# A change to a kernel

A Trainium2 kernel in Tile. Each change is traced through the code before it is run; then its result is given, and at the end why.

## The inputs

From the reference program:

~~~python
kernel_name = 'mk_conv_preact_d2_conv_nchw256_329d81'
~~~

The reference program's inputs, by name, type and shape:

~~~text
x: float32 [4, 256, 48, 48]
L0_conv_conv_w: float32 [256, 256, 3, 3]
L0_conv_conv_b: float32 [256]
L0_conv_bn_gamma: float32 [256]
L0_conv_bn_beta: float32 [256]
L0_conv_bn_mean: float32 [256]
L0_conv_bn_var: float32 [256]
L0_conv_qkv_w: float32 [768, 256]
L0_conv_qkv_b: float32 [768]
L0_conv_proj_w: float32 [256, 256]
L0_conv_proj_b: float32 [256]
L1_conv_W_cat: float32 [45, 256, 3, 3]
L1_conv_W_scale: float32 [256, 1536, 1, 1]
L1_conv_gamma: float32 [256]
L1_conv_beta: float32 [256]
~~~

## The kernel

This version passes the check below. Parts that the changes do not touch are left out, as marked.

~~~python
from contextlib import ExitStack
import concourse.bass as bass
import concourse.tile as tile
from concourse import mybir
from concourse.masks import make_identity
from concourse._compat import with_exitstack
F32 = mybir.dt.float32
F32R = mybir.dt.float32r
AF = mybir.ActivationFunctionType
ALU = mybir.AluOpType
AX = mybir.AxisListType
PSUM = bass.MemoryType.PSUM
B, C, HH, WW = 4, 256, 48, 48
N = HH * WW
P = 128
NH = C // P
HEADS = 8
D = C // HEADS
QS = float(D) ** -0.5
R = 8
CH = R * WW
NCK = N // CH
NT = N // P
TPC = CH // P
GSIZE = C // 32
DILATIONS = (1, 6, 12, 24, 36)
NG = 9 * len(DILATIONS)
EPS = 1e-5
PADW = WW + 2
QC = 512
SAFE = 60.0
DIRECT = (8,)
CATS = 4
PRODS = 5
CONV_B, BN_G, BN_B, BN_M, BN_V, Q_B, K_B, PROJ_B, G1, B1 = range(10)
NVEC = 10
# ... lines 37 to 49 left out
):
    nc = tc.nc
    const = ctx.enter_context(tc.tile_pool(name="const", bufs=1))
    small = ctx.enter_context(tc.tile_pool(name="small", bufs=2))
    vec = const.tile([P, NVEC, NH], F32, tag="vec", name="vec")
    nc.gpsimd.dma_start(out=vec, in_=vecs)
    ident = const.tile([P, P], F32, tag="ident", name="ident")
    make_identity(nc, ident)
    gsum = const.tile([P, P // GSIZE], F32, tag="gsum", name="gsum")
# ... lines 59 to 61 left out
    gmat = const.tile([P, P], F32, tag="gmat", name="gmat")
# ... lines 63 to 68 left out
    )
    def rstd_of(dst, var):
        nc.vector.tensor_scalar(dst, var, EPS, None, ALU.add)
        nc.scalar.activation(dst, dst, AF.Sqrt)
        nc.vector.reciprocal(dst, dst)
    def group_stats(t, psum_tile, pool, tag):
        st = pool.tile([P, NH, NCK, 6], F32, tag="gn_st", name=f"gn_st_{tag}")
        mv = pool.tile([P, NH, 2], F32, tag="gn_mv", name=f"gn_mv_{tag}")
        for h in range(NH):
            for c in range(NCK):
                nc.vector.bn_stats(st[:, h, c, :], t[:, h, c * CH : (c + 1) * CH])
            nc.vector.bn_aggr(mv[:, h, :], st[:, h].rearrange("p c s -> p (c s)"))
        return group_norm_of(mv, psum_tile, pool, tag)
    def group_norm_of(mv, psum_tile, pool, tag):
        mean = pool.tile([P, NH], F32, tag="gn_mean", name=f"gn_mean_{tag}")
        rstd = pool.tile([P, NH], F32, tag="gn_rstd", name=f"gn_rstd_{tag}")
# ... lines 85 to 87 left out
        d2 = pool.tile([P, NH], F32, tag="gn_d2", name=f"gn_d2_{tag}")
# ... lines 89 to 95 left out
    def normalized(pool, tag, name, t, mean, rstd):
        gn = pool.tile([P, NH, PADW * PADW], F32, tag=tag, name=name)
# ... lines 98 to 112 left out
    def window(gn, h, r0, dy, dx):
        return gn[:, h, 1 + r0 + dy : 1 + r0 + dy + R, 1 + dx : 1 + dx + WW]
    def conv_norm(pool, tag):
        bn_s = pool.tile([P, NH], F32, tag="bn_s", name=f"bn_s_{tag}")
        bn_t = pool.tile([P, NH], F32, tag="bn_t", name=f"bn_t_{tag}")
        rstd_of(bn_s, vec[:, BN_V, :])
        nc.vector.tensor_tensor(bn_s, bn_s, vec[:, BN_G, :], ALU.mult)
        nc.vector.tensor_tensor(bn_t, vec[:, CONV_B, :], vec[:, BN_M, :], ALU.subtract)
        nc.vector.tensor_tensor(bn_t, bn_t, bn_s, ALU.mult)
        nc.vector.tensor_tensor(bn_t, bn_t, vec[:, BN_B, :], ALU.add)
        return bn_s, bn_t
    def batch_norm_of(yst, pool, tag):
        ymv = pool.tile([P, NH, 2], F32, tag="ymv", name=f"ymv_{tag}")
        ysc = pool.tile([P, NH], F32, tag="ysc", name=f"ysc_{tag}")
        ysh = pool.tile([P, NH], F32, tag="ysh", name=f"ysh_{tag}")
        for o in range(NH):
            nc.vector.bn_aggr(ymv[:, o, :], yst[:, o].rearrange("p c s -> p (c s)"))
        rstd_of(ysc, ymv[:, :, 1])
        nc.vector.tensor_tensor(ysc, ysc, vec[:, G1, :], ALU.mult)
        nc.vector.tensor_tensor(ysh, ymv[:, :, 0], ysc, ALU.mult)
        nc.vector.tensor_tensor(ysh, vec[:, B1, :], ysh, ALU.subtract)
        return ysc, ysh
    def general():
# ... lines 136 to 138 left out
        with tc.tile_pool(name="g_x", bufs=1) as g_x, tc.tile_pool(
            name="g_s", bufs=2
        ) as g_s, tc.For_i(0, B, 1) as b:
            xt = g_x.tile([P, NH, N], F32, tag="gx", name="gx")
# ... lines 143 to 153 left out
            with tc.tile_pool(name="g_y", bufs=1) as g_y:
                yt = g_y.tile([P, NH, N], F32, tag="gy", name="gy")
                st = g_y.tile([P, NH, NCK, 6], F32, tag="gst", name="gst")
# ... lines 157 to 163 left out
        with tc.tile_pool(name="g_f", bufs=1) as g_f:
            st = g_f.tile([P, B, NH, NCK, 6], F32, tag="gst", name="gst_all")
            for b in range(B):
                nc.sync.dma_start(out=st[:, b], in_=st_d[b])
            sta = g_f.tile([P, NH, B * NCK, 6], F32, tag="gsta", name="gsta")
# ... lines 169 to 171 left out
            for b in range(B):
                yt = g_f.tile([P, NH, N], F32, tag="gy", name=f"gyf_{b}")
                xt = g_f.tile([P, NH, N], F32, tag="gx", name=f"gxf_{b}")
# ... lines 175 to 186 left out
    def general_layer0(xt, g_s):
        with tc.tile_pool(name="g_w0", bufs=1) as w0, tc.tile_pool(
            name="g_act0", bufs=1
        ) as act0, tc.tile_pool(name="g_work0", bufs=2) as work0, tc.tile_pool(
            name="g_ps_s", bufs=3, space=PSUM
        ) as ps_s, tc.tile_pool(name="g_ps_a", bufs=1, space=PSUM) as ps_a:
            wc = w0.tile([P, NH, 9, C], F32, tag="wc", name="g_wc")
            wqkv = w0.tile([P, NH, 3, C], F32, tag="wqkv", name="g_wqkv")
            wp = w0.tile([P, NH, C], F32, tag="wp", name="g_wp")
            vb = w0.tile([P, C], F32, tag="vb", name="g_vb")
# ... lines 197 to 200 left out
            ones = w0.tile([P, D], F32, tag="ones", name="g_ones")
            nc.vector.memset(ones, 1.0)
            neg = w0.tile([P, P], F32, tag="neg", name="g_neg")
            nc.vector.memset(neg, -1.0)
            bn_s, bn_t = conv_norm(w0, "g")
            def ps2(name):
                return ps_s.tile([P, 2, 512], F32, tag="s", name=name)
            mean, rstd = group_stats(xt, lambda: ps2("g_ps_st")[:, 0, :], g_s, "g0")
            gn = normalized(act0, "a", "g_gn", xt, mean, rstd)
            hid = act0.tile([P, NH, N], F32, tag="h", name="g_hid")
# ... lines 211 to 226 left out
            q = act0.tile([P, NH, PADW * PADW], F32, tag="a", name="g_q")
            k_ = act0.tile([P, NH, N], F32, tag="k", name="g_k")
            vT = act0.tile([P, NT, C], F32, tag="v", name="g_vT")
# ... lines 230 to 259 left out
            ao = act0.tile([P, NH, N], F32, tag="h", name="g_ao")
            for g in range(NH):
                for c in range(NCK):
                    cols = slice(c * CH, (c + 1) * CH)
                    mxp = work0.tile([P, TPC, 4, NCK], F32, tag="mxp", name=f"g_mxp_{g}_{c}")
                    mx = work0.tile([P, TPC, 4], F32, tag="mx", name=f"g_mx_{g}_{c}")
# ... lines 266 to 284 left out
                    mxb = work0.tile([P, TPC, P], F32, tag="mxb", name=f"g_mxb_{g}_{c}")
# ... lines 286 to 294 left out
                    mrow = work0.tile([P, CH], F32, tag="mrow", name=f"g_mrow_{g}_{c}")
                    nc.vector.tensor_copy(mrow, pt[:, 0, :CH])
                    num = ps_a.tile([P, 512], F32, tag="num", name=f"g_num_{g}_{c}")
                    den = ps_a.tile([P, 512], F32, tag="den", name=f"g_den_{g}_{c}")
                    for m in range(NT):
                        ps = []
                        for pair in range(2):
# ... lines 302 to 319 left out
                            p = work0.tile(
# ... lines 321 to 335 left out
                    rden = work0.tile([P, CH], F32, tag="rden", name=f"g_rden_{g}_{c}")
# ... lines 337 to 355 left out
    def general_layer1(xt, yt, st, g_s):
        with tc.tile_pool(name="g_w1", bufs=1) as w1, tc.tile_pool(
            name="g_work1", bufs=2
        ) as work1, tc.tile_pool(name="g_ps_1", bufs=1, space=PSUM) as ps_1:
            wcat = w1.tile([P, NH, 9, NG], F32, tag="wcat", name="g_wcat")
            wsc = w1.tile([P, (1 + len(DILATIONS)) * NH, C], F32, tag="wsc", name="g_wsc")
            nc.sync.dma_start(out=wcat, in_=cat_w)
            nc.sync.dma_start(out=wsc, in_=scale_w)
            def misc(name):
                return ps_1.tile([P, 512], F32, tag="misc", name=name, bufs=2)
# ... lines 366 to 368 left out
            for c in range(NCK):
# ... lines 370 to 380 left out
                lg = work1.tile([NG, CH], F32, tag="lw", name=f"g_lg_{c}")
# ... lines 382 to 388 left out
                mx = work1.tile([P, nb], F32, tag="mx1", name=f"g_mx1_{c}")
                nc.vector.tensor_reduce(mx, lt, AX.X, ALU.max)
                e = work1.tile([P, nb, 9], F32, tag="e1", name=f"g_e1_{c}")
# ... lines 392 to 395 left out
                sm = work1.tile([P, nb], F32, tag="sm1", name=f"g_sm1_{c}")
# ... lines 397 to 407 left out
                w = work1.tile([NG, CH], F32, tag="lw", name=f"g_w_{c}")
                nc.scalar.copy(w, pw[:NG, :CH])
                wv = w.rearrange("p (r w) -> p r w", w=WW)
                py = ps_1.tile([P, 2, 512], F32, tag="y", name=f"g_py_{c}")
                def mix(n, rhs):
                    for o in range(NH):
                        for i in range(NH):
                            nc.tensor.matmul(
                                py[:, o, :CH],
                                wsc[:, n * NH + i, o * P : (o + 1) * P],
                                rhs(i),
                                start=(n == 0 and i == 0),
                                stop=(n == len(DILATIONS) and i == NH - 1),
                            )
                mix(0, lambda i: window(gn, i, c * R, 0, 0))
                for n, d in enumerate(DILATIONS):
                    cat = work1.tile([P, NH, CH], F32, tag="cat", name=f"g_cat_{c}_{n}")
# ... lines 425 to 428 left out
                    for sy, sx in taps:
# ... lines 430 to 437 left out
                        pb = ps_1.tile([P, 512], F32, tag="w", name=f"g_wb_{c}_{k}", bufs=2)
# ... lines 439 to 455 left out
                        prod = work1.tile([P, NH, CH], F32, tag="prod", name=f"g_prod_{c}_{k}")
# ... lines 457 to 464 left out
    hsum = const.tile([P, P // D], F32, tag="hsum", name="hsum")
    nc.vector.tensor_reduce(hsum, ident.rearrange("p (g k) -> p g k", k=D), AX.X, ALU.add)
    hmat = const.tile([P, P], F32, tag="hmat", name="hmat")
# ... lines 468 to 471 left out
    bound = const.tile([P, B, NH], F32, tag="bound", name="bound")
    x1_d = tc.dram_tile([B, P, NH, N], F32, name="x1_d")
    y_d = tc.dram_tile([B, P, NH, N], F32, name="y_d")
    with tc.tile_pool(name="w", bufs=1) as wpool, tc.tile_pool(
        name="act", bufs=1
    ) as act, tc.manual_schedule():
        def image_of(src, b):
            return src[b].rearrange("(h p) r w -> p h (r w)", p=P)
        def keep(tag, name):
            return act.tile([P, NH, N], F32, tag=tag, name=name)
# ... lines 482 to 484 left out
        wc = wpool.tile([P, NH, 9, C], F32, tag="wc", name="wc")
        wqkv = wpool.tile([P, NH, 3, C], F32, tag="wqkv", name="wqkv")
        wp = wpool.tile([P, NH, C], F32, tag="wp", name="wp")
        vbc = wpool.tile([P, NH], F32, tag="vbc", name="vbc")
        wcat = wpool.tile([P, NH, 9, NG], F32, tag="wcat", name="wcat")
        wsc = wpool.tile([P, (1 + len(DILATIONS)) * NH, C], F32, tag="wsc", name="wsc")
# ... lines 491 to 494 left out
        nc.gpsimd.dma_start(out=vbc, in_=v_b.rearrange("(h p) -> p h", p=P))
        nc.gpsimd.dma_start(out=wcat, in_=cat_w)
        nc.gpsimd.dma_start(out=wsc, in_=scale_w)
        ones = wpool.tile([P, D], F32, tag="ones", name="ones")
        nc.gpsimd.memset(ones, 1.0)
        pick = wpool.tile([2 * NG, NG], F32R, tag="pick", name="pick")
        nc.vector.tensor_tensor(
            pick, ident[: 2 * NG, :NG], ident[: 2 * NG, NG : 2 * NG], ALU.add
        )
        lgs = [wpool.tile([P, CH], F32, tag=f"lg{j}", name=f"lg{j}") for j in range(2)]
        for lg in lgs:
            nc.gpsimd.memset(lg, 0.0)
        yst = wpool.tile([P, NH, B * NCK, 6], F32, tag="yst", name="yst")
        bn_s, bn_t = conv_norm(wpool, "f")
        pads = []
        for j in range(2):
            t = act.tile([P, NH, PADW * PADW], F32, tag=f"pad{j}", name=f"pad{j}")
# ... lines 512 to 518 left out
        def inside(t, h, r0=0, rows=HH):
            return t[:, h, 1 + r0 : 1 + r0 + rows, 1 : 1 + WW]
        def rows_of(t):
            return t.rearrange("p (r w) -> p r w", w=WW)
        def normalize(dst, src, mean, rstd, h):
            nc.vector.tensor_scalar(
                dst, src, mean[:, h : h + 1], rstd[:, h : h + 1], ALU.subtract, ALU.mult
            )
        class Norm:
            def __init__(self, tag, b):
                self.name = f"{tag}_{b}"
                self.st = small.tile([P, NH, NCK, 6], F32, tag=f"st{tag}", name=f"st{self.name}")
                self.mv = small.tile([P, NH, 2], F32, tag=f"mv{tag}", name=f"mv{self.name}")
            def part(self, h, c, t):
                nc.vector.bn_stats(self.st[:, h, c, :], t)
            def finish(self, psum_tile):
                mean = small.tile([P, NH], F32, tag="gmean", name=f"gmean_{self.name}")
                rstd = small.tile([P, NH], F32, tag="grstd", name=f"grstd_{self.name}")
                d2 = small.tile([P, NH], F32, tag="gd2", name=f"gd2_{self.name}")
# ... lines 538 to 548 left out
                pv = psum_tile(f"pv_{self.name}")
                nc.tensor.matmul(pv[:, :NH], gmat, d2, start=True, stop=True)
                rstd_of(rstd, pv[:, :NH])
                self.mean, self.rstd = mean, rstd
        MM = 27.0 / 16 * CH
        def conv_qkv(b, gn, psum_tile, q, k_, vT, after):
            hid = keep("h", f"hid_{b}")
            for c in range(NCK):
                for o in range(NH):
# ... lines 558 to 569 left out
                    nc.scalar.activation(
                        hid[:, o, c * CH : (c + 1) * CH], pc[:, :CH], AF.Relu,
                        bias=bn_t[:, o : o + 1], scale=bn_s[:, o : o + 1],
                    )
                    yield MM
            for c in range(NCK):
                cols = slice(c * CH, (c + 1) * CH)
                for g in range(NH):
                    for s, dst, bias in ((0, q, Q_B), (1, k_, K_B)):
# ... lines 579 to 587 left out
                        nc.scalar.activation(
                            dst[:, g, cols], pq[:, :CH], AF.Identity, bias=vec[:, bias, g : g + 1]
                        )
                        yield 2 * MM
            qm = small.tile([P, NH], F32, tag="qm", name=f"qm_{b}")
            km = small.tile([P, NH], F32, tag="km", name=f"km_{b}")
            for t in range(0, NT, 2):
                pv = psum_tile(f"pv_{b}_{t}").rearrange("p (s c) -> p s c", s=2)
                for s in range(2):
                    for i in range(NH):
# ... lines 598 to 603 left out
                        )
                nc.scalar.copy(vT[:, t : t + 2, :], pv)
                if t // 2 < 4:
                    dst, src, g = ((qm, q, 0), (qm, q, 1), (km, k_, 0), (km, k_, 1))[t // 2]
                    nc.vector.tensor_reduce(
                        dst[:, g : g + 1], src[:, g, :], AX.X, ALU.max, apply_absolute_value=True
                    )
                if t // 2 == 4:
                    nc.vector.tensor_tensor(qm, qm, km, ALU.mult)
                    nc.vector.tensor_scalar(qm, qm, QS, None, ALU.mult)
                yield 4 * MM * C / CH
            pb = psum_tile(f"pb_{b}")
            nc.tensor.matmul(pb[:, :NH], hmat, qm, start=True, stop=True)
            nc.vector.tensor_copy(bound[:, b, :], pb[:, :NH])
            after()
        CONV_QKV = MM * (NCK * NH * (18 + 4) + NT * 2 * C / CH)
        def attention(b, q, k_, vT, pools, spare, project):
            ps_s, ps_a, work0 = pools
            ao = keep("h", f"ao_{b}")
            units = [(g, q0) for q0 in range(0, N, QC) for g in range(NH)]
            heads = [slice(j * D, (j + 1) * D) for j in range(4)]
            def ps2(name):
                return ps_s.tile([P, 2, 512], F32, tag="s", name=name)
            def scores(u, m):
                g, q0 = units[u]
                n = min(QC, N - q0)
                ss = [ps2(f"se_{b}_{u}_{m}_{pair}") for pair in range(2)]
                for j, r in enumerate(heads):
                    nc.tensor.matmul(
                        ss[j // 2][:, j % 2, :n],
                        k_[r, g, m * P : (m + 1) * P],
                        q[r, g, q0 : q0 + n],
                        start=True,
                        stop=True,
                    )
                ps = []
                for pair in range(2):
                    p = work0.tile(
                        [P, 2, QC], F32, tag=f"p{pair}", name=f"p_{b}_{u}_{m}_{pair}", bufs=3
                    )
                    nc.scalar.activation(p[:, :, :n], ss[pair][:, :, :n], AF.Exp, scale=QS)
                    ps.append(p)
                return ps
            state = {}
            def weigh(u, m, ps):
                g, q0 = units[u]
                n = min(QC, N - q0)
                if m == 0:
                    state[u] = dict(
                        num=ps_a.tile([P, 512], F32, tag="num", name=f"num_{b}_{u}"),
                        acc=work0.tile([P, 4, QC], F32, tag="acc", name=f"acc_{b}_{u}"),
                    )
                st = state[u]
                for j, r in enumerate(heads):
                    nc.tensor.matmul(
                        st["num"][r, :n],
                        vT[:, m, g * P + j * D : g * P + (j + 1) * D],
                        ps[j // 2][:, j % 2, :n],
                        start=(m == 0),
                        stop=(m == NT - 1),
                    )
                if m in DIRECT:
                    if m == DIRECT[0]:
                        st["den"] = ps_a.tile([P, 512], F32, tag="den", name=f"den_{b}_{u}")
                    sums(u, [p[:, jj, :n] for p in ps for jj in range(2)], m == DIRECT[0], False)
                elif m == 0:
                    st["first"] = ps
                else:
                    for pair in range(2):
                        a = st["acc"][:, 2 * pair : 2 * pair + 2, :n]
                        other = st["first"][pair][:, :, :n] if m == 1 else a
                        nc.vector.tensor_tensor(a, other, ps[pair][:, :, :n], ALU.add)
                if m == NT - 1:
                    st["out"] = work0.tile([P, QC], F32, tag="out", name=f"no_{b}_{u}")
                    nc.vector.tensor_copy(st["out"][:, :n], st["num"][:, :n])
            def sums(u, rhs, start, stop):
                for j, r in enumerate(heads):
                    nc.tensor.matmul(state[u]["den"][r, : rhs[j].shape[1]], ones, rhs[j],
                                     start=start, stop=stop)
            def close(u):
                g, q0 = units[u]
                n = min(QC, N - q0)
                st = state[u]
                sums(u, [st["acc"][:, j, :n] for j in range(4)], False, True)
                t = work0.tile([P, QC], F32, tag="rden", name=f"rt_{b}_{u}", bufs=1)
                nc.vector.transpose(t[:, :n], st["den"][:, :n])
                rc = work0.tile([P, QC // D], F32, tag="rc", name=f"rc_{b}_{u}")
                nc.vector.reciprocal(
                    rc[:, : n // D], t[:, :n].rearrange("p (k d) -> p k d", d=D)[:, :, 0]
                )
                nc.vector.transpose(
                    t[:, :n].rearrange("p (k d) -> p k d", d=D),
                    rc[:, : n // D].unsqueeze(2).to_broadcast([P, n // D, D]),
                )
                nc.vector.tensor_tensor(
                    ao[:, g, q0 : q0 + n], st["out"][:, :n], t[:, :n], ALU.mult
                )
                state.pop(u)
            steps = [(u, m) for u in range(len(units)) for m in range(NT)]
            prev = None
            chunk = 0
            for i, (u, m) in enumerate(steps):
                ps = scores(u, m)
                if prev is not None:
                    weigh(*steps[i - 1], prev)
                prev = ps
                if m == 2 and u:
                    close(u - 1)
                if m == 6 and u % NH == 0:
                    while (chunk + 1) * CH <= units[u][1]:
                        project(chunk, ao, ps2(f"pp_{b}_{chunk}"))
                        chunk += 1
                if m > 4 and u > 1 and spare:
                    spare.pop(0)(ps_a)
            while spare:
                spare.pop(0)(ps_a)
            weigh(*steps[-1], prev)
            close(len(units) - 1)
            return ao, chunk
        def project(b, c, ao, pp, norm):
            t = pads[b % 2]
            for o in range(NH):
                for g in range(NH):
                    nc.tensor.matmul(
                        pp[:, o, :CH],
                        wp[:, g, o * P : (o + 1) * P],
                        ao[:, g, c * CH : (c + 1) * CH],
                        start=(g == 0),
                        stop=(g == NH - 1),
                    )
                x1 = inside(t, o, c * R, R)
                nc.vector.scalar_tensor_tensor(
                    out=x1, in0=rows_of(pp[:, o, :CH]), scalar=pbias[:, o : o + 1], in1=x1,
                    op0=ALU.add, op1=ALU.add,
                )
                norm.part(o, c, x1)
                nc.sync.dma_start(
                    out=rows_of(x1_d[b, :, o, c * CH : (c + 1) * CH]), in_=x1
                )
        def taps_of(c, n):
            d = DILATIONS[n]
            moves = [(0, 0)] + [
                (sy, sx) for sy in (-1, 0, 1) for sx in (-1, 0, 1) if sy or sx
            ]
            for sy, sx in moves:
                oy, ox = sy * d, sx * d
                y0, y1 = max(c * R, -oy), min(c * R + R, HH - oy)
                x0, x1 = max(0, -ox), min(WW, WW - ox)
                if y0 < y1 and x0 < x1:
                    yield 9 * n + 3 * (sy + 1) + sx + 1, oy, ox, y0, y1, x0, x1
        def spread(taps, own):
            rest = [(n, i) for n in taps if n not in own for i in range(len(taps[n]))]
            mine = [(n, i) for n in taps if n in own for i in range(len(taps[n]))]
            both = [((i + 0.5) / len(t), t[i]) for t in (rest, mine) for i in range(len(t))]
            return [t for _, t in sorted(both)]
        TAP_ELEMENTS = sum(
# ... lines 760 to 764 left out
        def dynamic_filters(b, ao, chunk, norm, other, pools):
# ... lines 766 to 768 left out
            def misc(name):
                return ps_m.tile([P, 512], F32, tag="misc", name=name)
            def run(ns):
                while ns > 0:
                    got = next(other, None)
                    if got is None:
                        return
                    spent[0] += got
                    ns -= got
            def weights(c):
                pg = misc(f"pg_{b}_{c}")
                for i in range(NH):
                    for k in range(9):
                        for s in range(2):
                            nc.tensor.matmul(
                                pg[64 * s : 64 * s + NG, :CH],
                                wcat[:, i, k, :],
                                window(gn, i, (c + s) * R, k // 3 - 1, k % 3 - 1),
                                start=(i == 0 and k == 0),
                                stop=(i == NH - 1 and k == 8),
                            )
                        yield MM
                lg = lgs[(c // 2) % 2]
                for s in range(2):
                    nc.scalar.copy(lg[64 * s : 64 * s + NG, :], pg[64 * s : 64 * s + NG, :CH])
                yield 0
                pt = misc(f"pt1_{b}_{c}")
# ... lines 796 to 801 left out
                e = work1.tile([P, 2 * TPC, NG], F32, tag="e1", name=f"e1_{b}_{c}", bufs=1)
# ... lines 803 to 805 left out
                mx = small.tile([P, nb], F32, tag="mx1", name=f"mx1_{b}_{c}")
# ... lines 807 to 814 left out
                sm = small.tile([P, nb], F32, tag="sm1", name=f"sm1_{b}_{c}")
# ... lines 816 to 821 left out
                parts = work1.tile(
                    [P, 2 * TPC, 2, NG], F32, tag="parts", name=f"parts_{b}_{c}", bufs=1
                )
                head = work1.tile([P, 2 * TPC, NG], F32R, tag="head", name=f"head_{b}_{c}", bufs=1)
                yield 0
                nc.vector.tensor_copy(head, e)
                nc.vector.tensor_copy(parts[:, :, 0, :], head.bitcast(F32))
                yield 0
                nc.vector.tensor_tensor(parts[:, :, 1, :], e, parts[:, :, 0, :], ALU.subtract)
                yield 0
                out = []
                for s in range(2):
# ... lines 834 to 840 left out
                    w = work1.tile([2 * NG, CH], F32R, tag="w", name=f"w_{b}_{c + s}", bufs=4)
                    nc.scalar.copy(w, pw[: 2 * NG, :CH])
                    out.append(w)
                    yield 0
                ready[c], ready[c + 1] = out
            ready = {}
            GUIDE = 2 * NCK // 2 * 9 * MM
            run(6000)
            while chunk < NCK:
                project(b, chunk, ao, ps_y.tile([P, 2, 512], F32, tag="y", name=f"pp_{b}_{chunk}"), norm)
                chunk += 1
            run(3000)
            for _ in norm.finish(misc):
                run(1500)
            for h in range(NH):
                normalize(inside(gn, h), inside(gn, h), norm.mean, norm.rstd, h)
                run(2000)
            for got in weights(0):
                if not got:
                    run(1000)
            mixes = NCK * (1 + len(DILATIONS)) * NH * NH * MM
            left = (CONV_QKV - spent[0]) if other is not None else 0.0
            rate = (max(left, 0.0) + GUIDE * (NCK // 2 - 1) * 2 / NCK + mixes) / TAP_ELEMENTS
            queue = []
            tap = 0
# ... lines 866 to 884 left out
            def mix(c, n, o, rhs, last=False):
                def go():
                    if n == 0 and o == 0:
                        py[c] = ps_y.tile([P, 2, 512], F32, tag="y", name=f"py_{b}_{c}")
# ... lines 889 to 900 left out
            def done(c):
                cols = slice(c * CH, (c + 1) * CH)
                yc = work1.tile([P, NH, CH], F32, tag="y", name=f"y_{b}_{c}")
                nc.scalar.copy(yc, py.pop(c)[:, :, :CH])
                for o in range(NH):
                    nc.vector.bn_stats(yst[:, o, b * NCK + c, :], yc[:, o, :])
                nc.sync.dma_start(out=y_d[b, :, :, cols], in_=yc)
            py = {}
            pace = [0.0, 0]
            STEPS = 36.0
            for c in range(NCK):
                if b == B - 1 and c == 1:
                    for bb, (ty, tx) in enumerate(again):
                        nc.sync.dma_start(out=ty[:, :, :N], in_=y_d[bb])
                        nc.sync.dma_start(out=tx[:, :, :N], in_=x1_d[bb])
                if c % 2 == 0:
# ... lines 917 to 927 left out
                for n, at in order:
                    k, oy, ox, y0, y1, x0, x1 = taps[n][at]
                    if at == 0:
                        cat = work1.tile(
# ... lines 932 to 934 left out
                        if n in own:
                            acc = ps_c.tile(
# ... lines 937 to 943 left out
                    pw = ps_w.tile([P, 512], F32, tag="w", name=f"wb_{b}_{c}_{k}")
# ... lines 945 to 960 left out
                    else:
                        prod = work1.tile(
# ... lines 963 to 993 left out
        pbias = wpool.tile([P, NH], F32, tag="pbias", name="pbias")
        norm0 = Norm("n0", 0)
        for h in range(NH):
            for c in range(NCK):
                norm0.part(h, c, x_first[:, h, c * CH : (c + 1) * CH])
        xs_next = []
        def stats_of(b, pool):
            norm = Norm("n0", b)
            for c in range(NCK):
                t = pool.tile([P, NH, CH], F32, tag="y", name=f"xst_{b}_{c}")
                nc.sync.dma_start(out=t, in_=image_of(x, b)[:, :, c * CH : (c + 1) * CH])
                for h in range(NH):
                    norm.part(h, c, t[:, h, :])
            return norm
        def merged(gen, at, work):
            total = 0.0
            for got in gen:
                total += got
                if work is not None and total > at:
                    work()
                    work = None
                yield got
        for b in range(B + 1):
            with tc.tile_pool(name=f"work1_{b}", bufs=2) as work1, tc.tile_pool(
                name=f"ps_c_{b}", bufs=2, space=PSUM
            ) as ps_c, tc.tile_pool(name=f"ps_w_{b}", bufs=3, space=PSUM) as ps_w, tc.tile_pool(
                name=f"ps_y_{b}", bufs=1, space=PSUM
            ) as ps_y, tc.tile_pool(name=f"ps_m_{b}", bufs=1, space=PSUM) as ps_m:
                def psc(name):
                    return ps_c.tile([P, 512], F32, tag="c", name=name)
                other = iter(())
                if b < B:
                    if b == 0:
                        for _ in norm0.finish(psc):
                            pass
                        for h in range(NH):
                            normalize(inside(pads[0], h), rows_of(x_first[:, h, :]), norm0.mean,
                                      norm0.rstd, h)
                    q, k_ = keep("q", f"q_{b}"), keep("k", f"k_{b}")
                    vT = act.tile([P, NT, C], F32, tag="v", name=f"vT_{b}")
                    norms = {}
                    def prepare(b=b, work1=work1):
                        if b + 1 < B:
                            norms[b + 1] = stats_of(b + 1, work1)
                    other = merged(
                        conv_qkv(b, pads[b % 2], psc, q, k_, vT, lambda: None), 40000.0, prepare
                    )
                if b == 0:
                    for _ in other:
                        pass
                    pb0 = psc("pb0")
                    for o in range(NH):
# ... lines 1046 to 1051 left out
                else:
                    if b == B:
                        again = [
                            (keep("q", "y_0"), keep("k", "x1_0")),
                            (act.tile([P, NH, N], F32, tag="v", name="y_1"), pad_0),
                            (wpool.tile([P, NH, N], F32, tag="wc", name="y_2"), keep("h", "x1_2")),
# ... lines 1058 to 1061 left out
            def load_pad(b):
                for h in range(NH):
                    nc.sync.dma_start(
                        out=inside(pads[b % 2], h), in_=x[b, h * P : (h + 1) * P]
                    )
            load_pad(b)
            spare = []
            if b + 1 < B:
                load_pad(b + 1)
                nn = norms[b + 1]
                fin = [None]
                def step(ps_a, nn=nn, fin=fin, b=b):
                    if fin[0] is None:
                        fin[0] = nn.finish(
                            lambda name: ps_a.tile([P, 512], F32, tag="den", name=name)
                        )
                    next(fin[0], None)
                def piece(h, r0, b=b, nn=nn):
                    t = inside(pads[(b + 1) % 2], h, r0, R)
                    return lambda ps_a: normalize(t, t, nn.mean, nn.rstd, h)
                spare = [("den", step)] * 3 + [
                    ("any", piece(h, r0)) for h in range(NH) for r0 in range(0, HH, R)
                ]
            norm1 = Norm("n1", b)
            with tc.tile_pool(name=f"work0_{b}", bufs=2) as work0, tc.tile_pool(
                name=f"ps_s_{b}", bufs=3, space=PSUM
            ) as ps_s, tc.tile_pool(name=f"ps_a_{b}", bufs=1, space=PSUM) as ps_a:
# ... lines 1089 to 1093 left out
        with tc.tile_pool(name="last", bufs=1) as last:
            t = [last.tile([P, NH, N], F32, tag=f"last{j}", name=f"last{j}") for j in range(2)]
# ... lines 1096 to 1109 left out
    def unsafe():
        with tc.tile_pool(name="flag", bufs=1) as fp, tc.tile_pool(
            name="ps_f", bufs=1, space=PSUM
        ) as ps_f:
            okay = fp.tile([P, B * NH], F32, tag="okay", name="okay")
# ... lines 1115 to 1117 left out
            ones = fp.tile([P, 1], F32, tag="ones", name="flag_ones")
            nc.vector.memset(ones, 1.0)
            pf = ps_f.tile([P, 512], F32, tag="f", name="pf")
            nc.tensor.matmul(pf[:1, : B * NH], ones, okay, start=True, stop=True)
            count = fp.tile([1, 1], F32, tag="count", name="count")
            nc.vector.tensor_reduce(count, pf[:1, : B * NH], AX.X, ALU.add)
            flag = fp.tile([1, 1], mybir.dt.int32, tag="flag", name="flag")
# ... lines 1125 to 1144 left out
):
# ... lines 1146 to 1148 left out
    def halves(w):
        w = np.asarray(w)
        w = w.reshape(w.shape[0] // P, P, *w.shape[1:])
        return np.ascontiguousarray(np.swapaxes(w, 0, 1))
    def conv_weight(w):
        w = np.asarray(w)
        return halves(w.reshape(w.shape[0], w.shape[1], 9).transpose(1, 2, 0))
# ... lines 1156 to 1180 left out
    args = [
        nc.dram_tensor(f"in_{n}", a.shape, mybir.dt.from_np(a.dtype), kind="ExternalInput").ap()
        for n, a in arrays.items()
    ]
    args.append(nc.dram_tensor("out", (B, C, HH, WW), F32, kind="ExternalOutput").ap())
# ... lines 1186 to 1190 left out
~~~

## The check

Each version is built for the chip and then run in the instruction-level simulator with its race detector on. The run must end, and the outputs must be finite and agree with the reference within bounds. A version can fail by a data race, a semaphore race, a deadlock, NaN or inf, wrong values, a read of memory that it has not written, or a refusal by the build. The simulator fills memory that was never written with NaN and refuses most reads of bytes that still belong to an earlier tile. Tile gives a tile its slot at its first write; tiles of one tag take their slots in the order in which the code first writes them, while other ready work may be reordered; a deadlock over slots is found when the kernel is built. The race detector takes semaphore waits and drains, with what follows from them, as order. Queue order serves between TensorE's matmuls and transposes, except in the row-tile case below; on another engine it does not order a compute instruction's write after an earlier compute instruction's read, whatever the distance. It also counts as data races, when nothing orders them, two engines on one PSUM bank and 32-partition quadrant, reads included; two matmuls from different row tiles of one tiling mode into one bank and quadrant; and two Pool instructions in which different Q7 cores both read or both write the same 16 partitions, the cores being counted from each operand's start partition. A wait on an engine's compute instruction covers its earlier compute instructions. Most reads of SBUF or PSUM bytes last written under another tensor's name are refused, padding included.

## Change 1, to the kernel above

~~~diff
--- before.py
+++ after.py
@@ -29,7 +29,7 @@
 PADW = WW + 2
 QC = 512
 SAFE = 60.0
-DIRECT = (8,)
+DIRECT = (5, 11)
 CATS = 4
 PRODS = 5
 CONV_B, BN_G, BN_B, BN_M, BN_V, Q_B, K_B, PROJ_B, G1, B1 = range(10)
@@ -550,6 +550,10 @@
                 nc.tensor.matmul(pv[:, :NH], gmat, d2, start=True, stop=True)
                 rstd_of(rstd, pv[:, :NH])
                 self.mean, self.rstd = mean, rstd
+                self.shift = small.tile([P, NH], F32, tag="gshift", name=f"gshift_{self.name}")
+                nc.vector.scalar_tensor_tensor(
+                    out=self.shift, in0=mean, scalar=-1.0, in1=rstd, op0=ALU.mult, op1=ALU.mult
+                )
         MM = 27.0 / 16 * CH
         def conv_qkv(b, gn, psum_tile, q, k_, vT, after):
             hid = keep("h", f"hid_{b}")
@@ -572,6 +576,8 @@
                         bias=bn_t[:, o : o + 1], scale=bn_s[:, o : o + 1],
                     )
                     yield MM
+            part = small.tile([P, 2, NH, NCK], F32, tag="qkpart", name=f"qkpart_{b}")
+            top = small.tile([P, 2, NH], F32, tag="qktop", name=f"qktop_{b}")
             for c in range(NCK):
                 cols = slice(c * CH, (c + 1) * CH)
                 for g in range(NH):
@@ -588,9 +594,11 @@
                         nc.scalar.activation(
                             dst[:, g, cols], pq[:, :CH], AF.Identity, bias=vec[:, bias, g : g + 1]
                         )
+                        nc.vector.tensor_reduce(
+                            part[:, s, g, c : c + 1], dst[:, g, cols], AX.X, ALU.max,
+                            apply_absolute_value=True,
+                        )
                         yield 2 * MM
-            qm = small.tile([P, NH], F32, tag="qm", name=f"qm_{b}")
-            km = small.tile([P, NH], F32, tag="km", name=f"km_{b}")
             for t in range(0, NT, 2):
                 pv = psum_tile(f"pv_{b}_{t}").rearrange("p (s c) -> p s c", s=2)
                 for s in range(2):
@@ -603,102 +611,93 @@
                             stop=(i == NH - 1),
                         )
                 nc.scalar.copy(vT[:, t : t + 2, :], pv)
-                if t // 2 < 4:
-                    dst, src, g = ((qm, q, 0), (qm, q, 1), (km, k_, 0), (km, k_, 1))[t // 2]
-                    nc.vector.tensor_reduce(
-                        dst[:, g : g + 1], src[:, g, :], AX.X, ALU.max, apply_absolute_value=True
-                    )
-                if t // 2 == 4:
-                    nc.vector.tensor_tensor(qm, qm, km, ALU.mult)
-                    nc.vector.tensor_scalar(qm, qm, QS, None, ALU.mult)
+                if t == 0:
+                    nc.vector.tensor_reduce(top, part, AX.X, ALU.max)
+                    nc.vector.tensor_tensor(top[:, 0], top[:, 0], top[:, 1], ALU.mult)
+                    nc.vector.tensor_scalar(top[:, 0], top[:, 0], QS, None, ALU.mult)
                 yield 4 * MM * C / CH
             pb = psum_tile(f"pb_{b}")
-            nc.tensor.matmul(pb[:, :NH], hmat, qm, start=True, stop=True)
+            nc.tensor.matmul(pb[:, :NH], hmat, top[:, 0], start=True, stop=True)
             nc.vector.tensor_copy(bound[:, b, :], pb[:, :NH])
             after()
         CONV_QKV = MM * (NCK * NH * (18 + 4) + NT * 2 * C / CH)
         def attention(b, q, k_, vT, pools, spare, project):
             ps_s, ps_a, work0 = pools
             ao = keep("h", f"ao_{b}")
-            units = [(g, q0) for q0 in range(0, N, QC) for g in range(NH)]
+            whole, rest = N // QC * QC, N % QC
+            units = [[(g, q0, QC, 0)] for q0 in range(0, whole, QC) for g in range(NH)]
+            units.append([(g, whole, rest, g * rest) for g in range(NH)])
+            assert NH * rest == QC
             heads = [slice(j * D, (j + 1) * D) for j in range(4)]
             def ps2(name):
                 return ps_s.tile([P, 2, 512], F32, tag="s", name=name)
             def scores(u, m):
-                g, q0 = units[u]
-                n = min(QC, N - q0)
                 ss = [ps2(f"se_{b}_{u}_{m}_{pair}") for pair in range(2)]
-                for j, r in enumerate(heads):
-                    nc.tensor.matmul(
-                        ss[j // 2][:, j % 2, :n],
-                        k_[r, g, m * P : (m + 1) * P],
-                        q[r, g, q0 : q0 + n],
-                        start=True,
-                        stop=True,
-                    )
-                ps = []
+                for g, q0, n, at in units[u]:
+                    for j, r in enumerate(heads):
+                        nc.tensor.matmul(
+                            ss[j // 2][:, j % 2, at : at + n],
+                            k_[r, g, m * P : (m + 1) * P],
+                            q[r, g, q0 : q0 + n],
+                            start=True,
+                            stop=True,
+                        )
+                p = work0.tile([P, 4, QC], F32, tag="p", name=f"p_{b}_{u}_{m}", bufs=3)
                 for pair in range(2):
-                    p = work0.tile(
-                        [P, 2, QC], F32, tag=f"p{pair}", name=f"p_{b}_{u}_{m}_{pair}", bufs=3
-                    )
-                    nc.scalar.activation(p[:, :, :n], ss[pair][:, :, :n], AF.Exp, scale=QS)
-                    ps.append(p)
-                return ps
+                    nc.scalar.activation(
+                        p[:, 2 * pair : 2 * pair + 2, :], ss[pair], AF.Exp, scale=QS
+                    )
+                return p
             state = {}
-            def weigh(u, m, ps):
-                g, q0 = units[u]
-                n = min(QC, N - q0)
+            def weigh(u, m, p):
                 if m == 0:
                     state[u] = dict(
                         num=ps_a.tile([P, 512], F32, tag="num", name=f"num_{b}_{u}"),
                         acc=work0.tile([P, 4, QC], F32, tag="acc", name=f"acc_{b}_{u}"),
                     )
                 st = state[u]
-                for j, r in enumerate(heads):
-                    nc.tensor.matmul(
-                        st["num"][r, :n],
-                        vT[:, m, g * P + j * D : g * P + (j + 1) * D],
-                        ps[j // 2][:, j % 2, :n],
-                        start=(m == 0),
-                        stop=(m == NT - 1),
-                    )
+                for i, (g, q0, n, at) in enumerate(units[u]):
+                    for j, r in enumerate(heads):
+                        nc.tensor.matmul(
+                            st["num"][r, at : at + n],
+                            vT[:, m, g * P + j * D : g * P + (j + 1) * D],
+                            p[:, j, at : at + n],
+                            start=(m == 0 and i == 0),
+                            stop=(m == NT - 1),
+                        )
                 if m in DIRECT:
                     if m == DIRECT[0]:
                         st["den"] = ps_a.tile([P, 512], F32, tag="den", name=f"den_{b}_{u}")
-                    sums(u, [p[:, jj, :n] for p in ps for jj in range(2)], m == DIRECT[0], False)
+                    sums(u, p, m == DIRECT[0], False)
                 elif m == 0:
-                    st["first"] = ps
+                    st["first"] = p
                 else:
-                    for pair in range(2):
-                        a = st["acc"][:, 2 * pair : 2 * pair + 2, :n]
-                        other = st["first"][pair][:, :, :n] if m == 1 else a
-                        nc.vector.tensor_tensor(a, other, ps[pair][:, :, :n], ALU.add)
+                    other = st["first"] if m == 1 else st["acc"]
+                    nc.vector.tensor_tensor(st["acc"], other, p, ALU.add)
                 if m == NT - 1:
                     st["out"] = work0.tile([P, QC], F32, tag="out", name=f"no_{b}_{u}")
-                    nc.vector.tensor_copy(st["out"][:, :n], st["num"][:, :n])
+                    nc.scalar.copy(st["out"], st["num"])
             def sums(u, rhs, start, stop):
                 for j, r in enumerate(heads):
-                    nc.tensor.matmul(state[u]["den"][r, : rhs[j].shape[1]], ones, rhs[j],
-                                     start=start, stop=stop)
+                    nc.tensor.matmul(
+                        state[u]["den"][r, :], ones, rhs[:, j, :], start=start, stop=stop
+                    )
             def close(u):
-                g, q0 = units[u]
-                n = min(QC, N - q0)
-                st = state[u]
-                sums(u, [st["acc"][:, j, :n] for j in range(4)], False, True)
+                sums(u, state[u]["acc"], False, True)
+                st = state.pop(u)
                 t = work0.tile([P, QC], F32, tag="rden", name=f"rt_{b}_{u}", bufs=1)
-                nc.vector.transpose(t[:, :n], st["den"][:, :n])
+                nc.vector.transpose(t, st["den"])
                 rc = work0.tile([P, QC // D], F32, tag="rc", name=f"rc_{b}_{u}")
-                nc.vector.reciprocal(
-                    rc[:, : n // D], t[:, :n].rearrange("p (k d) -> p k d", d=D)[:, :, 0]
-                )
+                nc.vector.reciprocal(rc, t.rearrange("p (k d) -> p k d", d=D)[:, :, 0])
                 nc.vector.transpose(
-                    t[:, :n].rearrange("p (k d) -> p k d", d=D),
-                    rc[:, : n // D].unsqueeze(2).to_broadcast([P, n // D, D]),
-                )
-                nc.vector.tensor_tensor(
-                    ao[:, g, q0 : q0 + n], st["out"][:, :n], t[:, :n], ALU.mult
-                )
-                state.pop(u)
+                    t.rearrange("p (k d) -> p k d", d=D),
+                    rc.unsqueeze(2).to_broadcast([P, QC // D, D]),
+                )
+                for g, q0, n, at in units[u]:
+                    nc.vector.tensor_tensor(
+                        ao[:, g, q0 : q0 + n], st["out"][:, at : at + n], t[:, at : at + n],
+                        ALU.mult,
+                    )
             steps = [(u, m) for u in range(len(units)) for m in range(NT)]
             prev = None
             chunk = 0
@@ -710,7 +709,7 @@
                 if m == 2 and u:
                     close(u - 1)
                 if m == 6 and u % NH == 0:
-                    while (chunk + 1) * CH <= units[u][1]:
+                    while (chunk + 1) * CH <= units[u][0][1]:
                         project(chunk, ao, ps2(f"pp_{b}_{chunk}"))
                         chunk += 1
                 if m > 4 and u > 1 and spare:
@@ -731,6 +730,7 @@
                         start=(g == 0),
                         stop=(g == NH - 1),
                     )
+            for o in range(NH):
                 x1 = inside(t, o, c * R, R)
                 nc.vector.scalar_tensor_tensor(
                     out=x1, in0=rows_of(pp[:, o, :CH]), scalar=pbias[:, o : o + 1], in1=x1,
@@ -787,10 +787,12 @@
                                 start=(i == 0 and k == 0),
                                 stop=(i == NH - 1 and k == 8),
                             )
-                        yield MM
+                        if k % 3 == 2:
+                            yield 3 * MM
                 lg = lgs[(c // 2) % 2]
                 for s in range(2):
                     nc.scalar.copy(lg[64 * s : 64 * s + NG, :], pg[64 * s : 64 * s + NG, :CH])
+                yield 0
                 yield 0
                 pt = misc(f"pt1_{b}_{c}")
                 for t in range(TPC):
@@ -828,7 +830,8 @@
                 nc.vector.tensor_copy(parts[:, :, 0, :], head.bitcast(F32))
                 yield 0
                 nc.vector.tensor_tensor(parts[:, :, 1, :], e, parts[:, :, 0, :], ALU.subtract)
-                yield 0
+                for _ in range(3):
+                    yield 0
                 out = []
                 for s in range(2):
                     pw = misc(f"pw_{b}_{c + s}")
@@ -845,7 +848,7 @@
                 ready[c], ready[c + 1] = out
             ready = {}
             GUIDE = 2 * NCK // 2 * 9 * MM
-            run(6000)
+            run(3500)
             while chunk < NCK:
                 project(b, chunk, ao, ps_y.tile([P, 2, 512], F32, tag="y", name=f"pp_{b}_{chunk}"), norm)
                 chunk += 1
@@ -857,9 +860,9 @@
                 run(2000)
             for got in weights(0):
                 if not got:
-                    run(1000)
+                    run(1300)
             mixes = NCK * (1 + len(DILATIONS)) * NH * NH * MM
-            left = (CONV_QKV - spent[0]) if other is not None else 0.0
+            left = (CONV_QKV - spent[0] - 9000.0) if other is not None else 0.0
             rate = (max(left, 0.0) + GUIDE * (NCK // 2 - 1) * 2 / NCK + mixes) / TAP_ELEMENTS
             queue = []
             tap = 0
@@ -907,7 +910,7 @@
                 nc.sync.dma_start(out=y_d[b, :, :, cols], in_=yc)
             py = {}
             pace = [0.0, 0]
-            STEPS = 36.0
+            STEPS = 24.0
             for c in range(NCK):
                 if b == B - 1 and c == 1:
                     for bb, (ty, tx) in enumerate(again):
@@ -996,23 +999,33 @@
         for h in range(NH):
             for c in range(NCK):
                 norm0.part(h, c, x_first[:, h, c * CH : (c + 1) * CH])
-        xs_next = []
-        def stats_of(b, pool):
-            norm = Norm("n0", b)
-            for c in range(NCK):
-                t = pool.tile([P, NH, CH], F32, tag="y", name=f"xst_{b}_{c}")
-                nc.sync.dma_start(out=t, in_=image_of(x, b)[:, :, c * CH : (c + 1) * CH])
-                for h in range(NH):
-                    norm.part(h, c, t[:, h, :])
-            return norm
-        def merged(gen, at, work):
+        def stats_of(b, pool, norm):
+            def load(i):
+                h, c = i % NH, i // NH
+                t = pool.tile([P, CH], F32, tag="xst", name=f"xst_{b}_{i}")
+                nc.sync.dma_start(
+                    out=t,
+                    in_=x[b, h * P : (h + 1) * P, c * R : (c + 1) * R].rearrange("p r w -> p (r w)"),
+                )
+                return t
+            ahead = load(0)
+            yield
+            for i in range(NH * NCK):
+                t = ahead
+                if i + 1 < NH * NCK:
+                    ahead = load(i + 1)
+                norm.part(i % NH, i // NH, t)
+                yield
+        def merged(gen, at, every, work):
             total = 0.0
             for got in gen:
                 total += got
-                if work is not None and total > at:
-                    work()
-                    work = None
+                if total > at:
+                    next(work, None)
+                    at += every
                 yield got
+            for _ in work:
+                pass
         for b in range(B + 1):
             with tc.tile_pool(name=f"work1_{b}", bufs=2) as work1, tc.tile_pool(
                 name=f"ps_c_{b}", bufs=2, space=PSUM
@@ -1031,12 +1044,13 @@
                                       norm0.rstd, h)
                     q, k_ = keep("q", f"q_{b}"), keep("k", f"k_{b}")
                     vT = act.tile([P, NT, C], F32, tag="v", name=f"vT_{b}")
-                    norms = {}
-                    def prepare(b=b, work1=work1):
-                        if b + 1 < B:
-                            norms[b + 1] = stats_of(b + 1, work1)
+                    nn, stats = None, iter(())
+                    if b + 1 < B:
+                        nn = Norm("n0", b + 1)
+                        stats = stats_of(b + 1, work1, nn)
                     other = merged(
-                        conv_qkv(b, pads[b % 2], psc, q, k_, vT, lambda: None), 40000.0, prepare
+                        conv_qkv(b, pads[b % 2], psc, q, k_, vT, lambda: None), 40000.0, 6000.0,
+                        stats,
                     )
                 if b == 0:
                     for _ in other:
@@ -1068,7 +1082,6 @@
             spare = []
             if b + 1 < B:
                 load_pad(b + 1)
-                nn = norms[b + 1]
                 fin = [None]
                 def step(ps_a, nn=nn, fin=fin, b=b):
                     if fin[0] is None:
@@ -1078,7 +1091,9 @@
                     next(fin[0], None)
                 def piece(h, r0, b=b, nn=nn):
                     t = inside(pads[(b + 1) % 2], h, r0, R)
-                    return lambda ps_a: normalize(t, t, nn.mean, nn.rstd, h)
+                    return lambda ps_a: nc.scalar.activation(
+                        t, t, AF.Identity, bias=nn.shift[:, h : h + 1], scale=nn.rstd[:, h : h + 1]
+                    )
                 spare = [("den", step)] * 3 + [
                     ("any", piece(h, r0)) for h in range(NH) for r0 in range(0, HH, R)
                 ]
~~~

### Trace

1. Hunks in order:
   - `DIRECT` goes from (8,) to (5, 11): it moves the first write of the PSUM tile of tag "den".
   - `finish` adds `shift`, [P, NH], tag "gshift" in `small`.
   - `conv_qkv` replaces `qm`/`km` by `part` [P,2,2,6] and `top` [P,2,2], with a reduce per chunk.
   - `attention` turns units into lists of segments, the last one packing both g. `p` becomes one [P,4,512] tile with bufs=3, `num` is copied by ScalarE, and `close` pops first.
   - The project test reads `units[u][0][1]`, and `project` splits its matmul and vector loops.
   - `weights` yields differently; `run`, `left` and `STEPS` get new pacing numbers.
   - `stats_of` and `merged` become incremental, with loads on tag "xst", [P, 384].
   - `nn` comes from the outer loop, and `piece` runs on ScalarE with `shift`.

2. Units. N = 2304, so whole = 2048, rest = 256, and 2·256 = 512 meets the assert. There are 4·2 + 1 = 9 units. Units 0 and 1 have q0 = 0, unit 2 has q0 = 512, and unit 8 holds (0, 2048, 256, 0) and (1, 2048, 256, 256). Every column of `ss`, `num` and `p` is covered, so the full-width `AF.Exp` reads 512 written columns.

3. Row tiles in `scores`. Head j uses K rows 32j and the bank `ss[j // 2][:, j % 2]`. In unit 8 the second segment reuses bank j with the same row tile j. Its `start=True` clears bits only; the first segment's data at columns 0..255 stays and nothing more accumulates there. No two row tiles share a bank.

4. Does `num` accumulate rightly in unit 8? At m=0, i=0 each quadrant r gets `start`, which clears the whole bank for that quadrant. At i=1 the columns 256..511 have clear bits, so `start=False` overwrites them and sets the bits. For m=1..17 both halves add on a chip. The Trainium skill's PSUM page gives this idiom for disjoint columns. On a chip the sum is right.

5. The `p` ring. At step m=2, `scores` writes p2 before `weigh(u, 1)` reads `first` = p0 and p1: three live tiles, three slots. At step m=3, p3 takes p0's slot after the m=1 add. At m=5 and m=11 the add is skipped and `sums` reads p directly, so all 18 chunks count once: 16 in `acc`, 2 direct. Bytes are 3·8 KiB, as with two tags of 3·4 KiB.

6. `den` for one unit: `start=True` at m=5, add at m=11, add in `close`. Each head writes its own quadrant, columns 0..511. Numerically right.

7. Who else takes tag "den"? `ps_a` has bufs=1, and `step` calls `nn.finish(lambda name: ps_a.tile([P, 512], F32, tag="den", name=name))`. The pop is `if m > 4 and u > 1 and spare:`, so it begins at u=2, m=5, with three `step` items ahead of the twelve pieces. Within one step the order is `scores`, `weigh(*steps[i - 1], prev)`, `close`, `project`, pop.

8. Code before the change. Den of unit 1 is read in `close(1)` at (2, 2). `step` runs at (2, 5), (2, 6), (2, 7). `weigh(2, 8)` runs at (2, 9) and first writes `den_0_2`. The finish tiles are done before that.

9. Code after the change, b=0:
   - (2, 5): `weigh(2, 4)`, then `step` 1 starts `finish`, up to its first yield.
   - (2, 6): `weigh(2, 5)` has m = DIRECT[0], so `den_0_2` is created and its matmuls take the only slot. Then `step` 2.
   - (2, 7): `weigh(2, 6)`, then `step` 3.

   Lines 538 to 548 of `finish` are left out. The printed tail from `pv = psum_tile(...)` on holds no yield, yet `finish` is a generator, so every yield precedes `pv`. Hence `pv` is made no earlier than `step` 2, which comes after `den_0_2` has the slot.

10. Can the slot come free before `pv`'s matmul? `den_0_2` is released after its last accessor. Still to come in code order are `weigh(2, 11)`'s `sums` at (2, 12), and `close(2)` at (3, 2) with four more matmuls and `nc.vector.transpose(t, st["den"])`. These matmuls are TensorE instructions written behind `pv`'s matmul. The block is under `tc.manual_schedule()`, so the written order should be the queue's order. The tensor engine page says matmuls start and complete in program order; only LDWEIGHTS is pulled ahead. `nc.tensor.matmul(pv[:, :NH], gmat, d2, ...)` therefore waits for a release that needs matmuls queued behind it. That is a cycle over slots.

11. Does an unseen line undo this? Lines 1089 to 1093 hold the call and must unwrap the tuples of `spare`; their text is not shown. Sending the pieces first would put normalization before its `nn.shift` and `nn.rstd`, so the three steps have to lead. If instructions were free to move, `close(2)` does not read `pv`, and the cycle could dissolve; the manual schedule speaks against that.

12. `part`/`top`: each (s, g, c) element of `part` is written in the second c loop before the reduce at t=0. The reduce over the last axis gives [P,2,2]. `top[:, 0]` holds the q maxima and is multiplied by those of k_, as `qm` was. The matmul rhs is [P, 2]. Legal and written.

13. `shift` = -mean·rstd, and Identity(rstd·x + shift) equals (x - mean)·rstd. It is written right after `rstd` in `finish`, before any piece. ScalarE on SBUF with [P,1] operands is legal.

14. `nc.scalar.copy(st["out"], st["num"])` reads PSUM after the m=17 matmuls; Tile orders it against the next `num`. In `close`, `state.pop(u)` follows `sums`, which still reads `state[u]`; the later lines use `st` and `units[u]`. In `project`, each o has its own bank of `pp`, so splitting the loops keeps the values.

15. `stats_of`: 12 loads in two slots, load i+1 written before part i reads, so two tiles are live. h = i % 2 and c = i // 2 cover every (h, c) of `st`. `merged` drains the rest at its end. `nn` keeps one object per b and is rebound before use. Pacing numbers alter only placement; parts of `pump` and `weights` are left out.

16. Weighing: the arithmetic of the packing, sums and statistics holds. The one fault found is the slot of tag "den": `DIRECT[0]` = 5 places unit 2's den before the finish tiles that share its single buffer, while its release stands behind them on TensorE. The forecast is that the build finds a deadlock in the first attention, at u=2.

Verdict before the run: it deadlocks (chance of passing: 6 in 100).

### Result

The version deadlocked.

~~~text
DeadlockException: Deadlock detected!
Tile pm_n0_1_1332 (needed by I-1333, InstMatmult from kernel.py::543) is waiting for a slot of tag 'den' of pool 'ps_a_0' (bufs=1); all of that tag's slots are held by den_0_2_1316.
If the tiles on a line above must be live at the same time, raise bufs= for their tag or give some of them another tag.
  line 1201, in kernel: with tile.TileContext(nc) as tc:
~~~

## Why change 1 failed

Another version passed the same check. Against the failing version:

~~~diff
--- before.py
+++ after.py
@@ -497,6 +497,8 @@
         nc.gpsimd.dma_start(out=wsc, in_=scale_w)
         ones = wpool.tile([P, D], F32, tag="ones", name="ones")
         nc.gpsimd.memset(ones, 1.0)
+        zeros = wpool.tile([P, D], F32, tag="zeros", name="zeros")
+        nc.gpsimd.memset(zeros, 0.0)
         pick = wpool.tile([2 * NG, NG], F32R, tag="pick", name="pick")
         nc.vector.tensor_tensor(
             pick, ident[: 2 * NG, :NG], ident[: 2 * NG, NG : 2 * NG], ALU.add
@@ -656,14 +658,18 @@
                         acc=work0.tile([P, 4, QC], F32, tag="acc", name=f"acc_{b}_{u}"),
                     )
                 st = state[u]
+                several = len(units[u]) > 1
+                if several and m == 0:
+                    for j, r in enumerate(heads):
+                        nc.tensor.matmul(st["num"][r, :], zeros, p[:, j, :], start=True, stop=False)
                 for i, (g, q0, n, at) in enumerate(units[u]):
                     for j, r in enumerate(heads):
                         nc.tensor.matmul(
                             st["num"][r, at : at + n],
                             vT[:, m, g * P + j * D : g * P + (j + 1) * D],
                             p[:, j, at : at + n],
-                            start=(m == 0 and i == 0),
-                            stop=(m == NT - 1),
+                            start=(m == 0 and not several),
+                            stop=(m == NT - 1 and i == len(units[u]) - 1),
                         )
                 if m in DIRECT:
                     if m == DIRECT[0]:
@@ -712,7 +718,7 @@
                     while (chunk + 1) * CH <= units[u][0][1]:
                         project(chunk, ao, ps2(f"pp_{b}_{chunk}"))
                         chunk += 1
-                if m > 4 and u > 1 and spare:
+                if m > 2 and u > 1 and spare:
                     spare.pop(0)(ps_a)
             while spare:
                 spare.pop(0)(ps_a)
~~~

`ps_a` has bufs=1, and its tag "den" serves both `den_{b}_{u}` and the PSUM tiles of `finish`, which `step` requests from `ps_a`. The old pop test `m > 4 and u > 1` runs the three `step` items at (2, 5), (2, 6) and (2, 7). In each loop turn `weigh` for the previous step comes before the pop. With `DIRECT = (5, 11)`, `weigh(2, 5)` at (2, 6) writes `den_0_2` first, and a later `step` then asks for `pm_n0_1`.

The slot frees only after `close(2)` at (3, 2). Its `sums` matmuls and the transpose of `den` are written behind the `pm` matmul I-1333, so the wait closes a cycle. The message names both tiles and the tag. The rule comes from the code and the message: under bufs=1, a tile cannot get its slot while the holder's last use is ordered behind it.

The passing kernel had the same shared tag, but `DIRECT = (8,)` first wrote den at (2, 9), after all three steps.

The repair's `m > 2` moves the steps to (2, 3), (2, 4) and (2, 5), after `close(1)` at (2, 2) and before `weigh(2, 5)` at (2, 6). That cures the order. The repair's other lines, the `zeros` matmuls and the `start`/`stop` flags for `num`, touch neither tag "den" nor the pops, so they have no part in this deadlock. The margin is exact: the third step is the last pop before den is created.

On a chip. The build stops while the instructions are being ordered, so no program exists and nothing reaches a chip.

The trace in hindsight. The forecast was right; steps 8 to 10 decided it by placing den's first write at (2, 6) between the first and second `step`. Step 10 picks the wrong first waiter: "`nc.tensor.matmul(pv[:, :NH], gmat, d2, ...)` therefore waits". The message names `pm_n0_1`, an earlier tile of `finish` made in left-out lines, needed by I-1333. `pv` would meet the same held slot but was not reached. Pool, tag, holder and cycle are as traced. Step 1 says that "`close` pops first"; the code runs `sums` before `state.pop(u)`, as step 14 states, and this had no part in the fault.

Steps 9 and 11 reasoned around left-out lines of `finish` and of the call. Step 10 guessed that `tc.manual_schedule()` keeps the written order; the deadlock supports that and closes step 11's doubt that the cycle might dissolve. The values argued in steps 4, 6 and 12 to 15 were not run in this version.

To carry over. When a change moves the first write of a tile in a bufs=1 tag, list every other user of that tag, helper callbacks included, and compare by loop step their uses with the new span from first write to last read. Where the order is fixed by hand, a tile first written inside that span deadlocks if the holder's last use is written behind that write on the same engine.
